# A change to a kernel

A Trainium2 kernel in raw Bass. Each change is traced through the code before it is run; then its result is given, and at the end why.

## The inputs

The reference program's inputs, by name, type and shape:

~~~text
x: float32 [32, 256, 128]
adj: float32 [32, 256, 256]
L0_gnn_epsilon: float32 []
L0_gnn_W1: float32 [128, 512]
L0_gnn_b1: float32 [512]
L0_gnn_rms_weight: float32 [512]
L0_gnn_W2: float32 [512, 128]
L0_gnn_b2: float32 [128]
L0_ffn_W_gat: float32 [128, 16]
L0_ffn_att_src: float32 [4, 4]
L0_ffn_att_dst: float32 [4, 4]
L0_ffn_b_gat: float32 [16]
L0_ffn_ln_gamma: float32 [16]
L0_ffn_ln_beta: float32 [16]
L0_ffn_W1: float32 [4, 128, 256]
L0_ffn_b1: float32 [4, 256]
L0_ffn_W2: float32 [4, 256, 128]
L0_ffn_b2: float32 [4, 128]
L0_ffn_edge_index: int32 [2, 524288]
~~~

## The kernel

This version passes the check below. Parts that the changes do not touch are left out, as marked.

~~~python
from contextlib import ExitStack
import concourse.bass as bass
from concourse import mybir
P = 128
GRAPHS, NODES, D = 32, 256, 128
H = 512
M = GRAPHS * NODES
TILES = M // P
EXPERTS, HEADS, F = 4, 4, 256
HK = HEADS * EXPERTS
EDGES = 524288
ECOLS = EDGES // P
ETILES = ECOLS + TILES
QUARTER = ECOLS // 4
ROW = 2 * HEADS + HK
OWN = M // P
# ... lines 17 to 21 left out
FULL_B, MID_B, KEEP_MID, KEEP_HIGH, OWNED = 3, 6, 64, 16, 384
MERGED = P * FULL_B + KEEP_MID + KEEP_HIGH + OWN
CHUNKS = OWNED // P
BATCH = 16
# ... lines 26 to 31 left out
LOW = -1e30
HC = H // P
FC = EXPERTS * F // P
GROUP, PAIR = 2 * P, 2
ARENA = 8 * OWNED * 2 + OWNED * ROW + 12 * OWNED
GROUPS = M // GROUP
KEPT = GROUPS // 4
EO = EXPERTS * D
PARTS = 4
PART_OWNERS, PART_TILES = P // PARTS, TILES // PARTS
BLOCK = 2
# ... lines 43 to 48 stand in the diff
          We1, be1, We2, be2, edges, out):
    fp32, i32, bf16 = mybir.dt.float32, mybir.dt.int32, mybir.dt.bfloat16
    ALU, ACT, AX = mybir.AluOpType, mybir.ActivationFunctionType, mybir.AxisListType
    ctx = ExitStack()
    with ctx:
        def sb(name, shape, dt=fp32):
            return ctx.enter_context(nc.sbuf_tensor("sb_" + name, shape, dt))
# ... lines 56 to 59 left out
        table = nc.dram_tensor("table", [M + 1, ROW], fp32, kind="Internal").ap()
        state = nc.dram_tensor("state", [M + 1, ROW], fp32, kind="Internal").ap()
        ident = sb("ident", [P, P])
        ones = sb("ones", [P, P])
        lower = sb("lower", [P, P])
        epsI = sb("epsI", [P, 4 * P])
        eps_c = sb("eps_c", [P, 1])
        w1 = sb("w1", [P, H])
# ... lines 68 to 74 stand in the diff
        bgat_r = sb("bgat_r", [P, HK])
        lng_r = sb("lng_r", [P, HK])
        lnb_r = sb("lnb_r", [P, HK])
# ... lines 78 to 86 stand in the diff
        lists = nc.dram_tensor("lists", [P * LIST, 1], i32, kind="Internal").ap()
        arena = sb("arena", [P, ARENA])
        def region(at):
# ... lines 90 to 136 left out
        marks = take([4, OWNED + 1])
        hot = [take([CHUNKS, OWN, BATCH], bf16) for _ in range(2)]
# ... lines 139 to 154 left out
        eo_back = [take([BLOCK_TILES, EO])] + [region(rows_at + k * CHUNKS * PART_OWNERS * ROW)([BLOCK_TILES, EO]) for k in range(PARTS - 1)]
# ... lines 156 to 182 left out
        chosen = epsI.rearrange("p (g c) -> p g c", g=PARTS)
# ... lines 184 to 207 left out
        agg = [late[:, k * part_words:(k + 1) * part_words].rearrange("p (t c) -> p t c", c=ROW) for k in range(2)]
        odd = [late[0:OWN, odd_at + k * part_words:odd_at + (k + 1) * part_words].rearrange("p (t c) -> p t c", c=ROW) for k in range(2)]
# ... lines 210 to 232 left out
        by_head = [iota_lo.rearrange("p a b -> p (a b)").bitcast(fp32)[:, k * OWNED:(k + 1) * OWNED] for k in range(2)]
        slow = [m[:, :].bitcast(fp32)[:, 0:TILES // 2 * ROW].rearrange("p (t c) -> p t c", c=ROW) for m in (far_lo, far_hi)]
# ... lines 235 to 237 left out
        sc = sb("sc", [P, TILES, EXPERTS])
        gates = sb("gates", [P, TILES, EXPERTS])
        ps_four = pb("four", [P, 4, 512])
        bank_T = ps_four[:, 0, :]
        bank_A = ps_four[:, 1, :]
        bank_O = ps_four[:, 2, :]
        bank_S = ps_four[:, 3, :]
        ps_H = pb("H", [P, 2, HC, NODES])
        ps_T = bank_T[:, :].rearrange("p (m n) -> p m n", m=2)
        ps_A, ps_Q = bank_A[:, 0:NODES], bank_A[:, NODES:NODES + 2]
        ps_O = bank_O[:, 0:2 * D].rearrange("p (u d) -> p u d", u=2)
        ps_B = bank_O[:, 2 * D:2 * D + 2 * ROW]
        ps_F = bank_O[:, 0:TILES]
        ps_R, ps_X = bank_S[:, 0:NODES], bank_S[:, NODES:2 * NODES]
# ... lines 252 to 258 stand in the diff
                 "idx_in_psum", "idx_done", "far_taken", "last_loaded", "terms_in_psum", "terms_ready",
                 "exp_in", "exp_done", "back_ready", "back_in_psum", "weights_back", "maxima_back", "vals_made",
                 "hots_built", "hi_ready", "rem_ready", "mid_ready", "lo_ready", "agg_in_psum", "agg_out",
                 "odd_moved", "diff_ready", "total_in_psum", "redo_ready",
                 "xn_ready", "adjT_in_psum", "adjT_ready", "aggT_in_psum", "aggT_ready", "h_in_psum",
                 "sq_ready", "ss_in_psum", "u_ready", "s_ready", "o_in_psum", "x1_ready", "x2n_ready",
# ... lines 265 to 274 stand in the diff
        tb_stored = [sem(f"tb_stored{p}") for p in range(2)]
        src_in, dst_in, state_in, row_stored = ([sem(f"{n}{p}") for p in range(2)]
# ... lines 277 to 280 left out
        eo_loaded = [sem(f"eo_loaded{k}") for k in range(PARTS)]
        rows_in = [sem(f"rows_in{g}") for g in range(PARTS)]
        odd_moved = [sem(f"odd_moved{g}") for g in range(PARTS)]
# ... lines 284 to 291 left out
        COUNTED_BEFORE, COUNT_STEPS = 58, 14
# ... lines 293 to 302 left out
        def some(eng, semaphore, value, most=GRAPHS):
            if not isinstance(value, int):
                eng.wait_ge(semaphore, value)
            elif value > 0:
                eng.wait_ge(semaphore, value if most is None else min(value, most))
# ... lines 308 to 310 left out
            return (i - p) // 2 if isinstance(i, int) else (i - p) >> 1
        def batch_rows(k):
# ... lines 313 to 322 stand in the diff
        def _(sp):
            for c in range(4):
                for k, m in enumerate((src, dst)):
                    sp.dma_start(m[:, c * QUARTER:(c + 1) * QUARTER],
                                 edges[k, :].rearrange("(p c) -> p c", p=P)[:, c * QUARTER:(c + 1) * QUARTER]).then_inc(quarter_loaded[c], 16)
            n = 0
            for to, of in (
# ... lines 330 to 341 stand in the diff
                (bgat_r[:, :], b_gat[None, :].to_broadcast([P, HK])),
                (lng_r[:, :], ln_g[None, :].to_broadcast([P, HK])),
                (lnb_r[:, :], ln_b[None, :].to_broadcast([P, HK])),
            ):
                with nc.allow_non_contiguous_dma(reason="small constants"):
                    sp.dma_start(to, of).then_inc(s["weights"], 16)
                n += 1
            assert n == 16
            def step(i, p):
                q = 1 - p
                if on(i, -2):
                    some(sp, x_loaded[p], 16 * half(i + 2, p), None)
                    sp.dma_start(xs[:, bass.ds(2 * (i + 2), 2), :], x_t[bass.ds(i + 2, 1), :, :, :][0]).then_inc(x_loaded[p], 16)
                if on(i, -1):
                    some(sp, s["adjT_in_psum"], i)
# ... lines 357 to 365 left out
            sp.dma_start(last_node[:, :], table[M - 1:M, :].to_broadcast([P, ROW])).then_inc(s["last_loaded"], 16)
# ... lines 367 to 372 left out
            def load(b):
                k = SLOT_OF[b]
                if turns(b) > 1:
                    sp.wait_ge(s["combined"], max(n for n in range(b) if SLOT_OF[n] == k) + 1)
                if k:
                    sp.wait_ge(s["agg_in_psum"], 2 * k)
                sp.dma_start(eo_back[k][:, :, :].rearrange("p (g k) c -> p g (k c)", g=BLOCK), out_b[b, :, :, :]).then_inc(eo_loaded[k], 16)
# ... lines 380 to 397 left out
            def rstore(g, n, signal):
                sp.dma_start(out_t[bass.ds(g, n), :, :, :].rearrange("g q u d -> q g u d"),
                             xs[:, bass.ds(PAIR * g, PAIR * n), :].rearrange("q (g u) d -> q g u d", g=n)).then_inc(signal, 16)
            loaded = 1
            for b in range(BLOCKS):
# ... lines 403 to 406 left out
                sp.wait_ge(s["combined"], b + 1)
                rstore(BLOCK * b, BLOCK, out_stored[1])
            assert loaded == BLOCKS
            for g in range(KEPT_TILES // PAIR):
                sp.wait_ge(s["combined"], BLOCKS + g + 1)
                rstore(GROUPS - KEPT + g, 1, out_stored[1])
            for g in range(KEPT - KEPT_TILES // PAIR):
                sp.wait_ge(s["others_combined"], PAIR * (g + 1))
                rstore(GROUPS - KEPT + KEPT_TILES // PAIR + g, 1, out_stored[0])
            sp.wait_ge(out_stored[0], 16 * (KEPT - KEPT_TILES // PAIR))
            sp.wait_ge(out_stored[1], 16 * (BLOCKS + KEPT_TILES // PAIR))
# ... lines 418 to 421 left out
        def _(pool):
            pool.memset(ident[:, :], 0.0).then_inc(s["const_a"], 1)
            pool.memset(ones[:, :], 1.0).then_inc(s["const_a"], 1)
            pool.wait_ge(s["const_a"], 2)
            pool.affine_select(out=ident[:, :], in_=ident[:, :], compare_op=ALU.not_equal, fill=1.0,
                               base=0, pattern=[[-1, P]], channel_multiplier=1).then_inc(s["pool_const"], 1)
            pool.affine_select(out=lower[:, :], in_=ones[:, :], compare_op=ALU.is_gt, fill=0.0,
                               base=0, pattern=[[-1, P]], channel_multiplier=1).then_inc(s["pool_const"], 1)
            pool.memset(zrow[:, :], 0.0).then_inc(s["zero_done"], 1)
            pool.memset(st0[:, 0:HEADS], LOW).then_inc(s["zero_done"], 1)
            pool.memset(st0[:, HEADS:ROW], 0.0).then_inc(s["zero_done"], 1)
            pool.iota(iota_lo[:, :, :], pattern=[[1, P], [0, FB]], base=0, channel_multiplier=0, allow_small_or_imprecise_dtypes=True).then_inc(s["iotas"], 1)
            pool.iota(iota_own[:, :], pattern=[[1, OWN]], base=0, channel_multiplier=0, allow_small_or_imprecise_dtypes=True).then_inc(s["iotas"], 1)
            pool.iota(owner_mid[:, :], pattern=[[-2, P]], base=-2 * (K_REAL // OWN) - 1, channel_multiplier=0, allow_small_or_imprecise_dtypes=True).then_inc(s["iotas"], 1)
            pool.iota(owner_low[:, :], pattern=[[0, 1]], base=K_REAL << 13, channel_multiplier=OWN << 13).then_inc(s["iotas"], 1)
            pool.iota(list_base[:, :], pattern=[[2 * LIST, P]], base=FOUND, channel_multiplier=0, allow_small_or_imprecise_dtypes=True).then_inc(s["iotas"], 1)
            pool.iota(self_keys[:, :], pattern=[[1 << 13, OWN]], base=(K_REAL << 13) + M - 1, channel_multiplier=OWN << 13).then_inc(s["iotas"], 1)
# ... lines 439 to 461 left out
            with pool.If(again > 0):
                pool.wait_ge(s["sorted_over"], 1)
                pool.iota(srcs[:, ECOLS:ETILES], pattern=[[P, TILES]], base=0, channel_multiplier=1).then_inc(s["iota_done"], 1)
                pool.iota(dsts[:, ECOLS:ETILES], pattern=[[P, TILES]], base=0, channel_multiplier=1).then_inc(s["iota_done"], 1)
# ... lines 466 to 485 left out
        def _(pe):
            pe.wait_ge(s["pool_const"], 2)
            pe.wait_ge(s["weights"], 16 * 16)
            def step(i, p):
# ... lines 490 to 509 left out
                if on(i, 1):
                    pe.wait_ge(s["aggT_ready"], i)
                    some(pe, s["u_ready"], i - 2)
                    for c in range(HC):
                        last = nc.tensor.matmul(ps_H[:, q, c, :], w1[:, c * P:(c + 1) * P], aggT[:, q, :], start=True, stop=True)
                    last.then_inc(s["h_in_psum"], 1)
                if on(i, 0):
                    pe.wait_ge(s["xn_ready"], i + 1)
                    pe.wait_ge(s["adjT_ready"], i + 1)
                    some(pe, s["aggT_ready"], i)
                    some(pe, s["ms_ready"], i + 3, None)
                    for mt in range(2):
                        last = nc.tensor.matmul(ps_A, xn[:, p, mt, :], adjT[:, p, mt, :],
                                                start=(mt == 0), stop=(mt == 1))
                    last.then_inc(s["aggT_in_psum"], 1)
                if on(i, 3):
# ... lines 526 to 536 stand in the diff
                    some(pe, s["x2nT_ready"], i - 4)
                    some(pe, s["rb_ready"], i - 2)
                    for u in range(2):
                        last = nc.tensor.matmul(ps_R[:, u * P:(u + 1) * P], root[:, 2 + u:3 + u].to_broadcast([P, P]),
                                                ident[:, :], start=True, stop=True)
                    last.then_inc(s["rb_in_psum"], 1)
                if on(i, 4):
                    pe.wait_ge(s["x2n_ready"], i - 3)
                    some(pe, s["x2nT_ready"], i - 4)
                    for u in range(2):
                        last = nc.tensor.transpose(ps_X[:, u * P:(u + 1) * P], x2n[:, p, u, :], ident[:, :])
                    last.then_inc(s["x2nT_in_psum"], 1)
                if on(i, 1):
                    pe.wait_ge(s["sq_ready"], i)
                    some(pe, s["ms_ready"], i + 3, None)
                    some(pe, s["aggT_ready"], i + 1)
                    for u in range(2):
                        for c in range(HC):
# ... lines 555 to 557 left out
                if isinstance(i, int) and i == COUNT_STEPS:
# ... lines 559 to 561 left out
                    nc.tensor.matmul(windows_bank, above[:, :], ident[:, :], start=True, stop=False)
                    nc.tensor.matmul(windows_bank, ones[0:1, :], list_base[:, :], start=False, stop=True).then_inc(s["above_in_psum"], 1)
            pe.wait_ge(s["iotas"], 6)
            piped(pe, step, COUNT_STEPS + 2)
            obank = [bank_T[:, :], bank_A[:, :]]
            def experts(g, p, outs):
                more = not isinstance(g, int) or g < GROUPS
                for k in range(PAIR):
                    if more:
                        for e in (2 * k, 2 * k + 1):
                            some(pe, s["hh_ready"], 4 * g + e - 3, None)
                            for c in range(2):
                                last = nc.tensor.matmul(halfH[e][:, c * GROUP:(c + 1) * GROUP], we1[:, e, c * P:(c + 1) * P],
                                                        x2nT[:, bass.ds(g * GROUP, GROUP)], start=True, stop=True)
                            last.then_inc(s["hh_in_psum"], 1)
# ... lines 577 to 584 stand in the diff
                        last.then_inc(s["eo_in_psum"], 1)
            def chunk_idx(c):
# ... lines 587 to 589 left out
                for k in range(2):
                    last = nc.tensor.transpose(idx_bank[c % 2][:, k * P:(k + 1) * P], turned[:, k, c * P:(c + 1) * P], ident[:, :])
                last.then_inc(s["idx_in_psum"], 1)
            pe.wait_ge(s["be2_ready"], 1)
            experts(0, 0, False)
            experts(1, 1, True)
            for first, past, c in IDX_AFTER:
                with pe.Fori(first, past) as j:
# ... lines 598 to 618 left out
            nc.tensor.matmul(bank_S[:, 0:1], ones[:, :], count[:, 3:4], start=True, stop=True).then_inc(s["total_in_psum"], 1)
            pe.wait_ge(s["redo_ready"], 1)
            again = pe.value_load(redo[0:1, 0:1], min_val=0, max_val=1)
            with pe.If(again > 0):
                def edge_tile(t, p, j):
                    pe.wait_ge(s["dstf_ready"], t + 1)
                    pe.wait_ge(src_in[p], 16 * j + 16)
                    nc.tensor.matmul(bank_T[:, 0:P], dstf[:, 0:1].to_broadcast([P, P]), ident[:, :], start=True, stop=True)
                    for h in range(HEADS):
                        last = nc.tensor.matmul(halfH[0][:, h * P:(h + 1) * P], srow[:, h:h + 1].to_broadcast([P, P]),
                                                ident[:, :], start=True, stop=True)
                    last.then_inc(s["as_in_psum"], 1)
                    pe.wait_ge(s["vals_ready"], t + 1)
                    nc.tensor.matmul(bank_S[:, 0:ACC], eq[:, :], vals[:, :], start=True, stop=True).then_inc(s["sum_in_psum"], 1)
                with pe.Fori(0, ETILES // 2) as j:
                    edge_tile(2 * j, 0, j)
                    edge_tile(2 * j + 1, 1, j)
# ... lines 636 to 649 stand in the diff
                    pe.wait_ge(s["by_head_ready"], 2 * g + k + 1)
# ... lines 651 to 656 stand in the diff
                        last = nc.tensor.transpose(obank[k][:, c * P:(c + 1) * P], soft[:, k, c * P:(c + 1) * P], ident[:, :])
                    last.then_inc(s["back_in_psum"], 1)
                for k in (2 * g, 2 * g + 1):
# ... lines 660 to 673 stand in the diff
                for e in range(EXPERTS):
                    nc.tensor.matmul(others_bank[n], ident[:, :], of[:, e * D:(e + 1) * D], start=(e == 0), stop=False)
                nc.tensor.matmul(others_bank[n], ident[:, :], xs[:, t, :], start=False, stop=True).then_inc(s["others_in_psum"], 1)
        @block.scalar
        def _(act):
            for c in range(4):
# ... lines 680 to 682 left out
                nc.scalar.activation(counted, valid[:, c, :], ACT.Identity, accum_out=valid_n[:, c:c + 1]).then_inc(s["valid_counted"], 1)
            act.wait_ge(s["owners_ready"], 1)
            act.wait_ge(s["iotas"], 6)
            def count_above(first, past):
                for o in range(first, past):
                    if o:
                        act.wait_ge(s["above_counted"], o)
                    nc.scalar.activation(sign_out, owner, ACT.Sign, bias=owner_mid[:, o:o + 1], scale=2.0,
# ... lines 691 to 697 left out
            def step(i, p):
# ... lines 699 to 705 left out
                if on(i, 0):
                    act.wait_ge(s["aggT_in_psum"], i + 1)
                    some(act, s["h_in_psum"], i - 1)
                    nc.scalar.activation(aggT[:, p, :], ps_A, ACT.Identity).then_inc(s["aggT_ready"], 1)
                if on(i, 2):
# ... lines 711 to 713 left out
                    nc.scalar.activation(rb[:, :], ps_R, ACT.Identity).then_inc(s["rb_ready"], 1)
                if on(i, 4):
# ... lines 716 to 718 left out
                    nc.scalar.activation(x2nT[:, bass.ds((i - 4) * NODES, NODES)], ps_X,
                                         ACT.Identity).then_inc(s["x2nT_ready"], 1)
# ... lines 721 to 726 left out
                if isinstance(i, int) and 0 <= i < COUNT_STEPS:
                    each = (P - COUNTED_BEFORE) // COUNT_STEPS
                    count_above(COUNTED_BEFORE + i * each, COUNTED_BEFORE + (i + 1) * each)
                if isinstance(i, int) and i == COUNT_STEPS:
                    act.wait_ge(s["above_in_psum"], 1)
                    nc.scalar.activation(window_at[:, :], windows_bank, ACT.Identity, scale=0.5).then_inc(s["windows_ready"], 1)
            piped(act, step, COUNT_STEPS + 2)
            obank = [bank_T[:, :], bank_A[:, :]]
            def evacuate(g, k, to):
                act.wait_ge(s["eo_in_psum"], PAIR * g + k + 1)
                nc.scalar.activation(to(g, k), obank[k], ACT.Identity).then_inc(s["eo_used"], 1)
# ... lines 738 to 741 left out
            def experts(g, p, to):
                some(act, s["eo_in_psum"], 2 * g - 2, None)
                for e in range(EXPERTS):
                    act.wait_ge(s["hh_in_psum"], 4 * g + e + 1)
                    for c in range(2):
                        last = nc.scalar.activation(hh[p][:, 2 * e + c, :], halfH[e][:, c * GROUP:(c + 1) * GROUP], ACT.Gelu,
                                                    bias=be1_c[:, 2 * e + c:2 * e + c + 1])
# ... lines 749 to 770 left out
                    nc.scalar.activation(small[:, 4:6, :], small[:, 2:4, :], ACT.Exp).then_inc(s["ee_ready"], 1)
            for p in range(2):
                act.wait_ge(eo_stored[p], 16 * (GROUPS - KEPT) // 2)
# ... lines 774 to 783 stand in the diff
            def mid(k):
                act.wait_ge(s["rem_ready"], k + 1)
                nc.scalar.activation(parts[k % 2][:, :, :, 1, :], batch_rows(k), ACT.Identity).then_inc(s["mid_ready"], 1)
            def back(g, k, first, signal):
# ... lines 788 to 800 stand in the diff
                back(g, 0, HEADS, "weights_back")
                act.wait_ge(s["maxima_back"], g + 1)
                act.wait_ge(s["vals_made"], g + 1)
                hi(2 * g)
# ... lines 805 to 810 stand in the diff
                    mark(g + 1)
                act.wait_ge(s["merge_in"], g + 1)
                nc.scalar.activation(agg[g % 2][:, :, 0:HEADS], agg[g % 2][:, :, 0:HEADS], ACT.Exp)
# ... lines 814 to 819 stand in the diff
                for e in range(EXPERTS):
                    at = slice(e * D, (e + 1) * D)
                    last = nc.scalar.activation(of[:, at], of[:, at], ACT.Identity, scale=gates[:, t, e:e + 1])
                last.then_inc(s["gated"], 1)
            def keep_sum(n):
                act.wait_ge(s["others_in_psum"], n + 1)
                nc.scalar.activation(xs[:, others[n][1], :], others_bank[n], ACT.Identity).then_inc(s["others_combined"], 1)
# ... lines 827 to 834 left out
        def _(dve):
# ... lines 836 to 857 left out
            def top(sources, outs, passes):
                for n in range(passes):
                    marks = []
# ... lines 861 to 864 left out
                    for x_, o, mark in zip(sources, outs, marks):
                        dve.wait_ge(s["sorted_"], mark)
# ... lines 867 to 891 left out
            def link1(ins):
                setup[0] += 1
                ins.then_inc(s["setup_chain"], 1)
                dve.wait_ge(s["setup_chain"], setup[0])
            dve.wait_ge(s["weights"], 16 * 16)
            dve.wait_ge(s["pool_const"], 2)
            link1(V.memset(epsI[:, :], 0.0))
            for k in (0, 3):
                link1(V.tensor_scalar(epsI[:, k * P:(k + 1) * P], ident[:, :], eps_c[:, 0:1], None, ALU.mult))
            for k in range(2):
                link1(V.tensor_tensor(watt[:, k, :], wcat[:, 2 * HEADS:ROW], att_r[:, k, :], ALU.mult))
# ... lines 903 to 913 stand in the diff
            def mean_var(k, n, src, stats, mvs):
                for u in range(2):
# ... lines 916 to 922 left out
            def rsqrt(name, v, y, w, scratch, count, fillers=()):
                n, fillers = [0], list(fillers)
                def chain(ins):
                    n[0] += 1
                    ins.then_inc(s[name], 1)
                    if fillers:
                        fillers.pop(0)()
# ... lines 930 to 944 left out
            def step(i, p):
                q = 1 - p
                peeled = isinstance(i, int)
                if on(i, 0):
# ... lines 949 to 951 left out
                    V.tensor_tensor(adjT[:, p, :, :].rearrange("p a b -> p (a b)"), bank_T[:, :], epsI[:, :], ALU.add).then_inc(s["adjT_ready"], 1)
                if on(i, -1):
                    if peeled:
                        dve.wait_ge(s["ln1_mv"], i + 2)
# ... lines 956 to 970 left out
                if on(i, -2):
# ... lines 972 to 975 left out
                    def aggregate():
                        alone(dve)
                        dve.wait_ge(s["ln1_stats"], i + 3)
                        V.bn_aggr(mv[:, p, 0, :], st[:, 0, :])
                    fillers += [load_stats,
                                lambda: V.bn_stats(st[:, 1, :], tiles(i + 2)[1]).then_inc(s["ln1_stats"], 1)]
                if on(i, -2):
                    fillers += [aggregate, lambda: V.bn_aggr(mv[:, p, 1, :], st[:, 1, :]).then_inc(s["ln1_mv"], 1)]
# ... lines 984 to 1005 left out
                if on(i, 3):
                    xg = xs[:, bass.ds(2 * (i - 3), 2), :]
                    dve.wait_ge(s["o_in_psum"], i - 2)
                    V.tensor_tensor(xg, xg, ps_O, ALU.add).then_inc(s["x1_ready"], 1)
# ... lines 1010 to 1042 left out
            for c in range(CHUNKS):
# ... lines 1044 to 1053 left out
                V.tensor_tensor(index[:, at], index[:, at].bitcast(i32), tmp[:, at], ALU.add).then_inc(s["own_ready"], 1)
# ... lines 1055 to 1060 left out
            V.reduce_sum(count[:, 0:1], empty, AX.X).then_inc(s["marks_made"], 1)
# ... lines 1062 to 1073 left out
            def hot_block(b, k):
# ... lines 1075 to 1077 left out
                V.tensor_tensor(hot_hi[k], far_hi[:, bass.ds(b * FB, FB)].unsqueeze(1).to_broadcast([P, OWN, FB]),
                                iota_lo[:, 0:OWN, :], ALU.is_equal).then_inc(s["hot_built"], 1)
# ... lines 1080 to 1092 left out
            V.tensor_scalar(count[:, 3:4], count[:, 3:4], float(OWN - OWNED), None, ALU.add).then_inc(s["diff_ready"], 1)
# ... lines 1094 to 1097 left out
            V.tensor_scalar(redo[:, :], bank_S[:, 0:1], 0.5, None, ALU.is_gt).then_inc(s["redo_ready"], 1)
# ... lines 1099 to 1108 left out
            with dve.If(again > 0):
# ... lines 1110 to 1117 left out
                dve.wait_ge(s["iota_done"], 2)
                LINKS = 11
                def edge_tile(t, p, j):
                    k = [0]
                    def chain(ins):
                        k[0] += 1
                        ins.then_inc(s["edge_chain"], 1)
                        dve.wait_ge(s["edge_chain"], LINKS * t + k[0])
# ... lines 1126 to 1131 left out
                    V.tensor_scalar(eq[:, :], bank_T[:, 0:P], dstf[:, 0:1], None, ALU.is_equal).then_inc(s["eq_ready"], 1)
# ... lines 1133 to 1144 left out
                    V.tensor_tensor(small[:, 3, :], strow[:, 0:HEADS], newrow[:, 0:HEADS], ALU.subtract).then_inc(s["mnew_ready"], 1)
# ... lines 1146 to 1151 left out
                    V.tensor_tensor(vals[:, HEADS:ACC].rearrange("p (h k) -> p h k", h=HEADS),
                                    srow[:, 2 * HEADS:ROW].rearrange("p (h k) -> p h k", h=HEADS),
                                    small[:, 4, :].unsqueeze(2).to_broadcast([P, HEADS, EXPERTS]), ALU.mult).then_inc(s["vals_ready"], 1)
# ... lines 1155 to 1184 left out
            def weights(g):
                dve.wait_ge(s["marks_ready"], g + 1)
# ... lines 1187 to 1195 left out
                V.tensor_tensor(a_s, a_s, w0, ALU.add)
                slink(V.tensor_tensor(w1_, w1_, w0, ALU.add))
                V.scalar_tensor_tensor(a_s, a_s, 0.2, a_s, ALU.mult, ALU.max)
                slink(V.scalar_tensor_tensor(w1_, w1_, 0.2, w1_, ALU.mult, ALU.max))
                V.tensor_tensor(a_s, a_s, w1_, ALU.subtract).then_inc(s["exp_in"], 1)
                V.tensor_tensor(a_d, w1_, self_x, ALU.mult).then_inc(s["back_ready"], 1)
            def values(g):
                dve.wait_ge(s["weights_back"], g + 1)
                for h in range(HEADS):
                    at = slice(2 * HEADS + h * EXPERTS, 2 * HEADS + (h + 1) * EXPERTS)
                    last = V.tensor_tensor(rows[:, g, :, :, at], rows[:, g, :, :, at],
                                           rows[:, g, :, :, HEADS + h].unsqueeze(3).to_broadcast([P, CHUNKS, PART_OWNERS, EXPERTS]), ALU.mult)
                last.then_inc(s["vals_made"], 1)
            def remainder(k):
                dve.wait_ge(s["hi_ready"], k + 1)
                V.tensor_tensor(batch_rows(k), batch_rows(k), parts[k % 2][:, :, :, 0, :], ALU.subtract).then_inc(s["rem_ready"], 1)
            def lowest(k):
                dve.wait_ge(s["mid_ready"], k + 1)
# ... lines 1214 to 1224 stand in the diff
                new_m, fe, NH = part_tiles(a_dst, g), part_tiles(far_e, g), [P, PART_TILES, HEADS]
                dve.wait_ge(odd_moved[g], 16)
                dve.wait_ge(s["agg_out"], 2 * g + 2)
                slink(V.tensor_tensor(new_m, old_m, fe, ALU.max))
                V.tensor_tensor(old_m, old_m, new_m, ALU.subtract)
                V.tensor_tensor(fe, fe, new_m, ALU.subtract).then_inc(s["merge_in"], 1)
                dve.wait_ge(s["merge_exp"], g + 1)
                V.tensor_tensor(den_n, den_n, old_m, ALU.mult)
                slink(V.tensor_tensor(fe, fe, part_tiles(far, g).unsqueeze(2).to_broadcast(NH), ALU.mult))
                for h in range(HEADS):
                    at = slice(h * EXPERTS, (h + 1) * EXPERTS)
                    V.tensor_tensor(acc_n[:, :, at], acc_n[:, :, at], old_m[:, :, h].unsqueeze(2).to_broadcast([P, PART_TILES, EXPERTS]), ALU.mult)
                    last = V.tensor_tensor(gf[:, :, at], fe[:, :, h].unsqueeze(2).to_broadcast([P, PART_TILES, EXPERTS]),
                                           far_h[:, at].unsqueeze(1).to_broadcast([P, PART_TILES, EXPERTS]), ALU.mult)
                slink(last)
                slink(V.tensor_tensor(den_n, den_n, fe, ALU.add))
                slink(V.tensor_tensor(acc_n, acc_n, gf[:, :, :], ALU.add))
                whole = agg[g % 2]
                slow_g = slow[g // 2][:, g % 2 * PART_TILES:(g % 2 + 1) * PART_TILES, :]
                slink(V.scalar_tensor_tensor(whole, whole, keep[:, 0:1], slow_g, ALU.mult, ALU.add))
            gates_n = [0]
            def glink(ins):
                gates_n[0] += 1
                ins.then_inc(s["gate_chain"], 1)
                dve.wait_ge(s["gate_chain"], gates_n[0])
# ... lines 1250 to 1254 left out
            def gating(g):
# ... lines 1256 to 1274 left out
                glink(V.tensor_tensor(gf[:, :, :], gf[:, :, :], over(lnb_r[:, :], T16, 1), ALU.add))
                glink(V.reduce_sum(sc_g, gf[:, :, :].rearrange("p t (h k) -> p t k h", h=HEADS), AX.X))
                glink(V.tensor_scalar(sc_g, sc_g, 1.0 / HEADS, None, ALU.mult))
                beaten = gw[:, :, 0:12].rearrange("p t (e f) -> p t e f", e=EXPERTS)
                for f in range(EXPERTS):
                    for e in range(f + 1, EXPERTS):
# ... lines 1281 to 1283 left out
                cnt = gf[:, :, 0:EXPERTS]
                glink(V.reduce_sum(cnt, beaten, AX.X))
                glink(V.tensor_scalar(cnt, cnt, 1.5, None, ALU.is_lt))
                glink(V.reduce_max(mean, sc_g, AX.X))
                V.tensor_tensor(sc_g, sc_g, over(mean, [P, PART_TILES, EXPERTS], 2), ALU.subtract).then_inc(s["gates_e"], 1)
                dve.wait_ge(s["gates_exp"], g + 1)
                glink(V.tensor_tensor(gates_g, gates_g, cnt, ALU.mult))
                glink(V.reduce_sum(mean, gates_g, AX.X))
                glink(V.reciprocal(mean, mean))
# ... lines 1293 to 1334 stand in the diff
                        if e:
                            dve.wait_ge(s["comb_chain"], base + (e - 1) * n + u + 1)
                        last = V.scalar_tensor_tensor(row, eo_kept[:, first + u, e * D:(e + 1) * D],
                                                      gates[:, TILES - PAIR * KEPT + first + u, e:e + 1], row, ALU.mult, ALU.add)
                        if e < EXPERTS - 1:
                            last.then_inc(s["comb_chain"], 1)
                        elif u % PAIR:
                            last.then_inc(s["combined"], 1)
# ... lines 1343 to 1365 left out
~~~

## The check

Each version is built for the chip and then run in the instruction-level simulator with its race detector on. The run must end, and the outputs must be finite and agree with the reference within bounds. A version can fail by a data race, a semaphore race, a deadlock, NaN or inf, wrong values, a read of memory that it has not written, or a refusal by the build. The simulator fills memory that was never written with NaN and refuses most reads of bytes that still belong to an earlier tile.

## Change 1, to the kernel above

~~~diff
--- before.py
+++ after.py
@@ -43,6 +43,7 @@
 BLOCK_TILES = BLOCK * PAIR
 BLOCKS = (GROUPS - KEPT) // BLOCK
 PART_BLOCKS = BLOCKS // (PARTS - 1)
+PER_BANK = 6
 SLOT_OF = (0, 1, 0, 1, 0, 1, 2, 0, 1, 2, 3, 0)
 KEPT_TILES = 10
 def build(nc, x, adj, eps, W1, b1, rms_w, W2, b2, W_gat, att_src, att_dst, b_gat, ln_g, ln_b,
@@ -68,7 +69,8 @@
         b1_c = sb("b1_c", [P, HC])
         rms_c = sb("rms_c", [P, HC])
         w2 = sb("w2", [P, HC, D])
-        b2_r = sb("b2_r", [1, D])
+        b2_r = sb("b2_r", [3, D])
+        b2_parts = sb("b2_parts", [3, 3, D], bf16)
         wcat = sb("wcat", [P, ROW])
         watt = sb("watt", [P, 2, HK])
         att_r = sb("att_r", [P, 2, HK])
@@ -78,9 +80,9 @@
         we1 = sb("we1", [P, EXPERTS, F])
         be1_c = sb("be1_c", [P, FC])
         we2 = sb("we2", [P, FC, D])
-        be2_r = sb("be2_r", [1, EO])
-        be2_parts = sb("be2_parts", [1, 3, EO], bf16)
-        ones_row = sb("ones_row", [1, P], bf16)
+        be2_r = sb("be2_r", [3, EO])
+        be2_parts = sb("be2_parts", [3, 3, EO], bf16)
+        ones_rows = sb("ones_rows", [3, P], bf16)
         xs = sb("xs", [P, TILES, D])
         x2nT = sb("x2nT", [P, M])
         outputs = nc.dram_tensor("outputs", [(GROUPS - KEPT) * P, PAIR * EO], fp32, kind="Internal").ap()
@@ -252,7 +254,9 @@
         windows_bank = bank_O[:, 2 * D + 2 * ROW:2 * D + 2 * ROW + P]
         idx_bank = [bank_S[:, 0:2 * P], bank_S[:, 2 * P:4 * P]]
         halfH = [ps_H[:, k, 2 * j:2 * j + 2, :].rearrange("p a b -> p (a b)") for k in range(2) for j in range(2)]
-        sums = [ps_H[:, :, :, :].rearrange("p a b n -> p (a b n)").rearrange("p (g w) -> p g w", g=4), ps_four[:, :, :]]
+        sums = [ps_H[:, :, :, :].rearrange("p a b n -> p (a b n)").rearrange("p (g w) -> p g w", g=4)[:, 0:3, :], ps_four[:, 0:3, :]]
+        marks_bank = [halfH[2], bank_O[:, :]]
+        block_bank = [bank_S[:, :], halfH[3]]
         banks = [bank_T[:, :], bank_A[:, :]] + halfH + [bank_O[:, :], bank_S[:, :]]
         names = ["valid_ready", "valid_counted", "prep", "sorted_", "sent_ready", "owners_ready", "above_counted", "above_in_psum", "windows_ready", "list_pad", "iotas", "hot_built",
                  "hot_used", "far_added", "merge_in", "merge_exp", "lists_stored", "windows_in", "own_prep", "marks_made", "marks_in_psum", "marks_ready", "by_head_ready", "rows_cleared", "slow_zero", "own_ready",
@@ -265,10 +269,10 @@
                  "x2nT_in_psum", "x2nT_ready", "tb_in_psum", "tb_ready", "weights", "const_a", "wcat_ready",
                  "state_init", "pool_const", "edges_loaded", "edges_ready", "sorted_over", "idx_ready", "dstf_ready",
                  "eq_ready", "as_in_psum", "mnew_ready", "ee_ready", "vals_ready", "sum_in_psum", "newrow_ready",
-                 "setup_chain", "be2_ready", "idx_out", "edge_chain", "gate_chain", "comb_chain", "ln1_stats", "ln1_mv", "ln2_stats",
+                 "setup_chain", "be2_ready", "b2_ready", "idx_out", "edge_chain", "gate_chain", "comb_chain", "ln1_stats", "ln1_mv", "ln2_stats",
                  "ln2_mv", "ms_ready", "newton", "root_ready", "rb_in_psum", "rb_ready", "gate_newton", "agg_in",
                  "gates_e", "gates_exp", "gates_ready", "hh_in_psum", "hh_ready", "eo_in_psum", "eo_used",
-                 "combined", "others_combined", "others_in_psum", "gated", "iota_done", "zero_done"]
+                 "scaled", "block_in_psum", "combined", "others_combined", "others_in_psum", "gated", "iota_done", "zero_done"]
         s = {n: sem(n) for n in names}
         x_loaded = [sem(f"x_loaded{p}") for p in range(2)]
         adj_loaded = [sem(f"adj_loaded{p}") for p in range(2)]
@@ -313,10 +317,15 @@
             return rows[:, k // 2, :, k % 2 * BATCH:(k % 2 + 1) * BATCH, :]
         def turns(b):
             return sum(SLOT_OF[n] == SLOT_OF[b] for n in range(b + 1))
+        def blocks_in(g):
+            if not g:
+                return [], []
+            of = [PART_BLOCKS * (g - 1) + b for b in range(PART_BLOCKS)]
+            return (of[:1], of[1:]) if g < PARTS - 1 else (of[:2], of[2:])
         def part_tiles(m, g):
             return m[:, g * PART_TILES:(g + 1) * PART_TILES]
         others = [(eo_kept[:, t, :], TILES - PAIR * KEPT + t) for t in range(KEPT_TILES, PAIR * KEPT)]
-        others_bank = [bank_T[:, 0:D], bank_A[:, 0:D]] + [h[:, 0:D] for h in halfH]
+        others_bank = [b_[:, 0:D] for b_ in (bank_T, bank_A, bank_O, halfH[0], halfH[1], halfH[2])]
         assert len(others) == len(others_bank)
         block = ctx.enter_context(nc.Block())
         @block.sync
@@ -330,12 +339,12 @@
                 (w1[:, :], W1), (b1_c[:, :], b1.rearrange("(c p) -> p c", p=P)),
                 (rms_c[:, :], rms_w.rearrange("(c p) -> p c", p=P)),
                 (w2[:, :, :], W2.rearrange("(c p) d -> p c d", p=P)),
-                (b2_r[:, :], b2[None, :]),
+                (b2_r[:, :], b2[None, :].to_broadcast([3, D])),
                 (eps_c[:, :], eps[None, :].to_broadcast([P, 1])),
                 (we1[:, :, :], We1.rearrange("e d f -> d e f")),
                 (be1_c[:, :], be1.rearrange("e (c p) -> p (e c)", p=P)),
                 (we2[:, :, :], We2.rearrange("e (c p) d -> p (e c) d", p=P)),
-                (be2_r[:, :], be2.rearrange("e d -> (e d)")[None, :]),
+                (be2_r[:, :], be2.rearrange("e d -> (e d)")[None, :].to_broadcast([3, EO])),
                 (wcat[:, 2 * HEADS:ROW], W_gat),
                 (att_r[:, 0, :], att_src.rearrange("h k -> (h k)")[None, :].to_broadcast([P, HK])),
                 (att_r[:, 1, :], att_dst.rearrange("h k -> (h k)")[None, :].to_broadcast([P, HK])),
@@ -526,11 +535,12 @@
                     pe.wait_ge(s["s_ready"], i - 2)
                     some(pe, s["x1_ready"], i - 3)
                     some(pe, s["tb_ready"], i - 4)
+                    pe.wait_ge(s["b2_ready"], 1)
+                    nc.tensor.matmul(ps_O, ones_rows[:, :], b2_parts[:, 2, :].unsqueeze(1).to_broadcast([3, 2, D]), start=True, stop=False)
                     for nt in range(2):
-                        nc.tensor.matmul(ps_O[:, nt, :], ones[0:1, :], b2_r[:, :], start=True, stop=False)
                         for c in range(HC):
                             last = nc.tensor.matmul(ps_O[:, nt, :], ss[:, q, c, nt * P:(nt + 1) * P], w2[:, c, :],
-                                                    start=False, stop=(c == HC - 1))
+                                                    start=False, stop=(nt == 1 and c == HC - 1))
                     last.then_inc(s["o_in_psum"], 1)
                 if on(i, 2):
                     pe.wait_ge(s["root_ready"], i + 2)
@@ -577,8 +587,7 @@
                     if outs:
                         pe.wait_ge(s["hh_ready"], 4 * g)
                         some(pe, s["eo_used"], 2 * (g - 1) + k - 1, None)
-                        for part in range(3):
-                            nc.tensor.matmul(obank[k], ones_row[:, :], be2_parts[:, part, :], start=(part == 0), stop=False)
+                        nc.tensor.matmul(obank[k], ones_rows[:, :], be2_parts[:, 2, :], start=True, stop=False)
                         for j in range(FC):
                             last = nc.tensor.matmul(obank[k][:, (j // 2) * D:(j // 2 + 1) * D], hh[1 - p][:, j, k * P:(k + 1) * P],
                                                     we2[:, j, :], start=False, stop=(j == FC - 1))
@@ -636,14 +645,23 @@
                 pe.wait_ge(s["rows_cleared"], 1)
             def mark(g):
                 if g:
-                    pe.wait_ge(s["agg_out"], 2 * g - 1)
+                    pe.wait_ge(s["agg_out"], 2 * g)
                     pe.wait_ge(s["marks_ready"], g)
                 for k, m in enumerate((self_, empty)):
-                    last = nc.tensor.matmul(halfH[2 + k][:, 0:OWNED], chosen[:, g, :], m, start=True, stop=True)
+                    last = nc.tensor.matmul(marks_bank[k][:, 0:OWNED], chosen[:, g, :], m, start=True, stop=True)
                 last.then_inc(s["marks_in_psum"], 1)
+            def block_sum(b):
+                pe.wait_ge(s["scaled"], b + 1)
+                some(pe, s["combined"], b - 1, None)
+                of = eo_back[SLOT_OF[b]]
+                for e in range(EXPERTS):
+                    last = nc.tensor.matmul(block_bank[b % 2], ident[:, :], of[:, :, e * D:(e + 1) * D],
+                                            start=(e == 0), stop=(e == EXPERTS - 1))
+                last.then_inc(s["block_in_psum"], 1)
             pe.wait_ge(s["marks_made"], 1)
             mark(0)
             for g in range(PARTS):
+                early, late_ = blocks_in(g)
                 if g:
                     pe.wait_ge(s["agg_out"], 2 * g)
                 for k in range(2):
@@ -651,6 +669,8 @@
                     for c in range(CHUNKS):
                         last = nc.tensor.transpose(halfH[k][:, c * P:(c + 1) * P], by_head[k][:, c * P:(c + 1) * P], ident[:, :])
                     last.then_inc(s["terms_in_psum"], 1)
+                for b in early:
+                    block_sum(b)
                 for k, ready in ((1, "back_ready"), (0, "exp_done")):
                     pe.wait_ge(s[ready], g + 1)
                     for c in range(CHUNKS):
@@ -660,14 +680,16 @@
                     pe.wait_ge(s["hots_built"], k + 1)
                     pe.wait_ge(s["lo_ready"], k + 1)
                     for b in range(BATCH):
-                        at = b % 4 * 3 * ROW
+                        at = b % PER_BANK * 3 * ROW
                         for c in range(CHUNKS):
-                            last = nc.tensor.matmul(sums[k % 2][0:OWN, b // 4, at:at + 3 * ROW], hot[k % 2][:, c, :, b],
+                            last = nc.tensor.matmul(sums[k % 2][0:OWN, b // PER_BANK, at:at + 3 * ROW], hot[k % 2][:, c, :, b],
                                                     parts[k % 2][:, c, b, :, :].rearrange("p s v -> p (s v)"),
                                                     start=(c == 0), stop=(c == CHUNKS - 1))
                     last.then_inc(s["agg_in_psum"], 1)
                 if g + 1 < PARTS:
                     mark(g + 1)
+                for b in late_:
+                    block_sum(b)
             pe.wait_ge(s["agg_out"], 2 * PARTS)
             for n, (of, t) in enumerate(others):
                 pe.wait_ge(s["gated"], n + 1)
@@ -774,10 +796,10 @@
             def mark(g):
                 act.wait_ge(s["marks_in_psum"], g + 1)
                 some(act, s["back_ready"], g, None)
-                nc.scalar.activation(marks[:, 0, 0:OWNED], halfH[2][:, 0:OWNED], ACT.Identity)
-                nc.scalar.activation(marks[:, 1, 0:OWNED], halfH[2][:, 0:OWNED], ACT.Identity, bias=ones[:, 0:1], scale=-1.0)
-                nc.scalar.activation(marks[:, 2, 0:OWNED], halfH[2][:, 0:OWNED], ACT.Identity, scale=LOW)
-                nc.scalar.activation(marks[:, 3, 0:OWNED], halfH[3][:, 0:OWNED], ACT.Identity, scale=LOW).then_inc(s["marks_ready"], 1)
+                nc.scalar.activation(marks[:, 0, 0:OWNED], marks_bank[0][:, 0:OWNED], ACT.Identity)
+                nc.scalar.activation(marks[:, 1, 0:OWNED], marks_bank[0][:, 0:OWNED], ACT.Identity, bias=ones[:, 0:1], scale=-1.0)
+                nc.scalar.activation(marks[:, 2, 0:OWNED], marks_bank[0][:, 0:OWNED], ACT.Identity, scale=LOW)
+                nc.scalar.activation(marks[:, 3, 0:OWNED], marks_bank[1][:, 0:OWNED], ACT.Identity, scale=LOW).then_inc(s["marks_ready"], 1)
             def hi(k):
                 some(act, s["agg_in_psum"], k - 1, None)
                 nc.scalar.activation(parts[k % 2][:, :, :, 0, :], batch_rows(k), ACT.Identity).then_inc(s["hi_ready"], 1)
@@ -788,13 +810,31 @@
                 act.wait_ge(s["back_in_psum"], 2 * g + (1 if k else 2))
                 nc.scalar.activation(rows[:, g, :, :, first:first + HEADS].rearrange("p c o h -> p c h o"),
                                      obank[k][:, 0:OWNED].rearrange("p (c h o) -> p c h o", c=CHUNKS, h=HEADS), ACT.Identity).then_inc(s[signal], 1)
-            mark(0)
-            for g in range(PARTS):
+            def scale_block(b):
+                act.wait_ge(s["gates_ready"], b // PART_BLOCKS + 1)
+                act.wait_ge(eo_loaded[SLOT_OF[b]], 16 * turns(b))
+                for u in range(BLOCK_TILES):
+                    for e in range(EXPERTS):
+                        of = eo_back[SLOT_OF[b]][:, u, e * D:(e + 1) * D]
+                        last = nc.scalar.activation(of, of, ACT.Identity, scale=gates[:, b * BLOCK_TILES + u, e:e + 1])
+                last.then_inc(s["scaled"], 1)
+            def by_heads(g):
                 act.wait_ge(rows_in[g], 16 * CHUNKS * PART_OWNERS)
                 for k in range(2):
                     some(act, s["terms_in_psum"], 2 * (g - 1) + k + 1, None)
                     nc.scalar.activation(by_head[k].rearrange("p (c h o) -> p c h o", c=CHUNKS, h=HEADS),
                                          rows[:, g, :, :, k * HEADS:(k + 1) * HEADS].rearrange("p c o h -> p c h o"), ACT.Identity).then_inc(s["by_head_ready"], 1)
+            mark(0)
+            for g in range(PARTS):
+                early, late_ = blocks_in(g)
+                if g < PARTS - 1:
+                    by_heads(g)
+                    for b in early:
+                        scale_block(b)
+                else:
+                    for b in early:
+                        scale_block(b)
+                    by_heads(g)
                 act.wait_ge(s["exp_in"], g + 1)
                 nc.scalar.activation(soft[:, 0, :], soft[:, 0, :], ACT.Exp).then_inc(s["exp_done"], 1)
                 back(g, 1, 0, "maxima_back")
@@ -805,6 +845,8 @@
                 hi(2 * g + 1)
                 mid(2 * g)
                 mid(2 * g + 1)
+                for b in late_[:2]:
+                    scale_block(b)
                 act.wait_ge(s["agg_out"], 2 * g + 2)
                 act.dma_start(agg[g % 2][OWN:P, :, :], odd[g % 2][:, :, :]).then_inc(odd_moved[g], 16)
                 if g + 1 < PARTS:
@@ -814,6 +856,8 @@
                 nc.scalar.activation(part_tiles(far_e, g), part_tiles(far_e, g), ACT.Exp).then_inc(s["merge_exp"], 1)
                 act.wait_ge(s["gates_e"], g + 1)
                 nc.scalar.activation(part_tiles(gates, g), part_tiles(sc, g), ACT.Exp).then_inc(s["gates_exp"], 1)
+                for b in late_[2:]:
+                    scale_block(b)
             act.wait_ge(s["gates_ready"], PARTS)
             def gate(n):
                 of, t = others[n]
@@ -903,11 +947,16 @@
                 V.reduce_sum(wcat[:, k * HEADS:(k + 1) * HEADS],
                              watt[:, k, :].rearrange("p (h k) -> p h k", h=HEADS), AX.X).then_inc(s["wcat_ready"], 1)
             link1(V.memset(var[:, :], 1.0))
-            V.memset(ones_row[:, :], 1.0)
-            for k in range(2):
-                link1(V.tensor_copy(be2_parts[:, k, :], be2_r[:, :]))
-                link1(V.tensor_tensor(be2_r[:, :], be2_r[:, :], be2_parts[:, k, :], ALU.subtract))
-            V.tensor_copy(be2_parts[:, 2, :], be2_r[:, :]).then_inc(s["be2_ready"], 1)
+            V.memset(ones_rows[:, :], 1.0)
+            def stack(of, to):
+                for k in range(2):
+                    link1(V.tensor_copy(to[:, k, :], of[:, :]))
+                    link1(V.tensor_tensor(of[:, :], of[:, :], to[:, k, :], ALU.subtract))
+                link1(V.tensor_scalar(to[:, 2, :], to[:, 0, :], ident[0:3, 0:1], None, ALU.mult))
+                link1(V.scalar_tensor_tensor(to[:, 2, :], to[:, 1, :], ident[0:3, 1:2], to[:, 2, :], ALU.mult, ALU.add))
+                return V.scalar_tensor_tensor(to[:, 2, :], of[:, :], ident[0:3, 2:3], to[:, 2, :], ALU.mult, ALU.add)
+            stack(b2_r, b2_parts).then_inc(s["b2_ready"], 1)
+            stack(be2_r, be2_parts).then_inc(s["be2_ready"], 1)
             def link(name, value, ins):
                 ins.then_inc(s[name], 1)
                 dve.wait_ge(s[name], value)
@@ -1214,11 +1263,12 @@
                 V.tensor_tensor(parts[k % 2][:, :, :, 2, :], batch_rows(k), parts[k % 2][:, :, :, 1, :], ALU.subtract).then_inc(s["lo_ready"], 1)
             def take_bank(k):
                 dve.wait_ge(s["agg_in_psum"], k + 1)
-                by_part = sums[k % 2][0:OWN, :, 0:4 * 3 * ROW].rearrange("p g (t u s v) -> p g t u s v", u=2, s=3, v=ROW)
-                tiles_ = slice(BATCH // 2 * (k % 2), BATCH // 2 * (k % 2 + 1))
-                outs = [m[k // 2 % 2][0:OWN, tiles_, :].rearrange("p (g t) v -> p g t v", g=4) for m in (agg, odd)]
-                for u, o in enumerate(outs):
-                    last = V.reduce_sum(o, by_part[:, :, :, u, :, :].rearrange("p g t s v -> p g t v s"), AX.X)
+                for first, past, each in ((0, 2, PER_BANK), (2, 3, BATCH - 2 * PER_BANK)):
+                    by_bank = sums[k % 2][0:OWN, first:past, 0:each * 3 * ROW].rearrange("p g (t u s v) -> p g t u s v", u=2, s=3, v=ROW)
+                    at = BATCH // 2 * (k % 2) + first * PER_BANK // 2
+                    for u, m in enumerate((agg, odd)):
+                        o = m[k // 2 % 2][0:OWN, at:at + (past - first) * each // 2, :].rearrange("p (g t) v -> p g t v", g=past - first)
+                        last = V.reduce_sum(o, by_bank[:, :, :, u, :, :].rearrange("p g t s v -> p g t v s"), AX.X)
                 last.then_inc(s["agg_out"], 1)
             def merge(g):
                 old_m, den_n, acc_n = agg[g % 2][:, :, 0:HEADS], agg[g % 2][:, :, HEADS:2 * HEADS], agg[g % 2][:, :, 2 * HEADS:ROW]
@@ -1293,42 +1343,35 @@
                 V.tensor_tensor(gates_g, gates_g, over(mean, [P, PART_TILES, EXPERTS], 2), ALU.mult).then_inc(s["gates_ready"], 1)
                 dve.wait_ge(s["gates_ready"], g + 1)
             def combine(b):
-                first = b * BLOCK_TILES
-                of = eo_back[SLOT_OF[b]]
-                dve.wait_ge(eo_loaded[SLOT_OF[b]], 16 * turns(b))
-                for e in range(EXPERTS):
-                    for u in range(BLOCK_TILES):
-                        row = xs[:, first + u, :]
-                        if e:
-                            dve.wait_ge(s["comb_chain"], (b * (EXPERTS - 1) + e - 1) * BLOCK_TILES + u + 1)
-                        last = V.scalar_tensor_tensor(row, of[:, u, e * D:(e + 1) * D], gates[:, first + u, e:e + 1],
-                                                      row, ALU.mult, ALU.add)
-                        if e < EXPERTS - 1:
-                            last.then_inc(s["comb_chain"], 1)
-                last.then_inc(s["combined"], 1)
+                dve.wait_ge(s["block_in_psum"], b + 1)
+                to = xs[:, b * BLOCK_TILES:(b + 1) * BLOCK_TILES, :]
+                V.tensor_tensor(to, to, block_bank[b % 2].rearrange("p (t d) -> p t d", t=BLOCK_TILES), ALU.add).then_inc(s["combined"], 1)
             for g in range(PARTS):
-                before = [PART_BLOCKS * (g - 1) + b for b in range(PART_BLOCKS)] if g else []
+                early, late_ = blocks_in(g)
                 hots_of(2 * g)
                 hots_of(2 * g + 1)
                 if g == PARTS - 1:
-                    combine(before.pop(0))
-                    combine(before.pop(0))
+                    for b in early:
+                        combine(b)
                 weights(g)
                 values(g)
                 remainder(2 * g)
                 remainder(2 * g + 1)
                 lowest(2 * g)
                 lowest(2 * g + 1)
-                for b in before[:len(before) // 2]:
-                    combine(b)
+                if g < PARTS - 1:
+                    for b in early:
+                        combine(b)
                 take_bank(2 * g)
                 take_bank(2 * g + 1)
-                for b in before[len(before) // 2:]:
+                merge(g)
+                for b in late_[:1]:
                     combine(b)
-                merge(g)
                 gating(g)
+                for b in late_[1:]:
+                    combine(b)
             def combine_kept(first, n):
-                base = BLOCKS * (EXPERTS - 1) * BLOCK_TILES + (EXPERTS - 1) * first
+                base = (EXPERTS - 1) * first
                 for e in range(EXPERTS):
                     for u in range(n):
                         row = xs[:, TILES - PAIR * KEPT + first + u, :]
~~~

### Trace

1. Inventory, in diff order.
- `PER_BANK = 6`.
- `b2_r` and `be2_r` grow to 3 partitions. `b2_parts` [3,3,D] bf16 is new, `be2_parts` has 3 partitions, and `ones_rows` replaces `ones_row`.
- `sums` shrinks to three banks each. `marks_bank` (H2, O) and `block_bank` (S, H3) are new.
- Semaphores `b2_ready`, `scaled` and `block_in_psum` are added.
- `blocks_in` is added and `others_bank` takes `bank_O` in place of `halfH[3]`.
- The bias DMAs broadcast to 3 rows.
- PE: one bias matmul for `ps_O`, one for `obank`, a stronger wait in `mark`, a new `block_sum`, and new sum addressing.
- ACT: `mark` reads the new banks; `scale_block` and `by_heads` are added, with a new order.
- DVE: `stack`, `take_bank` in two passes, `combine` reading PSUM, a new order, and a new `base` in `combine_kept`.

2. Does `stack` give the right three rows? After two rounds, `to[:,0]` and `to[:,1]` hold the high and middle parts and `of` holds the remainder, on all three partitions. Multiplying by `ident[0:3, 0:1]` leaves the high part in row 0. The next instruction adds the middle part in row 1, and the last adds the remainder in row 2. Every other product is zero. Each dependent pair is joined by `link1`, and the last instruction carries `b2_ready` or `be2_ready`. `ident` is covered by `dve.wait_ge(s["pool_const"], 2)`, and `b2_r` by `weights` at 256 (`n == 16` still holds). `ones_rows` is set before both signals on the in-order DVE queue. A ones matmul with K=3 therefore sums the three parts. The values hold, and all operands start at partition 0.

3. The `ps_O` bias. The output is [P,2,D] and the moving operand is [3,2,D], 256 columns in one bank. `start=True` clears the bank's bits once, then sets them on both halves, and each half accumulates with `start=False`. The earlier `ps_B` content keeps its data because only bits are cleared. Only the last matmul has `stop`; the Trainium skill (PSUM) says the last flag has no observable effect, and `experts` likewise stops only on its last slice. The wait `b2_ready` is met in DVE setup, before any step.

4. Sum geometry. ROW = 8+16 = 24, so one `b` takes 72 words. Six take 432 of 512. b = 0..5 go to bank 0, 6..11 to bank 1, 12..15 to bank 2 (288 words). In `take_bank`, pass one has each = 6, t = 3, g = 2, outputs `at` to `at+6` with at = 8*(k%2). Pass two has each = 4, t = 2, outputs `at+6` to `at+8`. Tile b = 7 sits in bank 1 at t = 0, u = 1, so it is row 3 of `odd`; 7//2 = 3 agrees. b = 15 gives row 6+1 = 7, which agrees. Each group in a bank finishes its three chunks before the next `start`, so no cleared bit hurts an open group.

5. Banks. `sums[0]` is H0, H1, H2; `sums[1]` is T, A, O. Could `mark(g)` overwrite H2 or O while `take_bank` reads? It now waits `agg_out` 2g, which covers both k = 2g-2 and k = 2g-1. Could sums 2g overwrite marks before ACT reads them? `lo_ready` follows `weights(g)`, which waits `marks_ready` g+1. By-head transposes use H0/H1 and back transposes T/A, after `agg_out` 2g at the loop head. These close.

6. `mark(0)` now writes bank O, where `ps_F` lives. The reader of `ps_F` is not printed. On PE, `mark(0)` follows the wait for `redo_ready` and later `marks_made`. If the read comes before `redo_ready` on DVE, it is ordered. The deciding lines are left out; this stays a residual doubt.

7. `block_sum(b)`: block 0 to S, block 1 to H3, block 2 to S. PE waits `combined` b-1: block 2 needs 1, so block 0 has been read; block 11 needs 10, so block 9 has been read. Nothing else printed in the loop uses S or H3. `total_in_psum` uses S earlier, and DVE has read it before `gates_ready`, on which `scaled` depends. Output is 512 columns; the moving operand is 4x128 = 512, one bank. The shapes differ in rank (2-D against 3-D) but agree in count; no printed rule refuses that. `ident` times four scaled expert slices gives the weighted sum, and DVE adds it to `xs` with one PSUM input. The value equals the old chain's up to rounding.

8. Who protects `eo_back`? ACT waits `eo_loaded` at 16*turns, scales in place and increments `scaled`. PE reads, then DVE increments `combined`. The reload in `load` waits `combined` for the slot's last block, so it also follows the PE read. Slots 1..3 also wait `agg_in_psum` 2k. A slot needs 4*512 = 2048 words and a part of `rows` has 3*32*24 = 2304. Each gate column is ready by `b // 4 + 1`.

9. Deadlock by hand. `blocks_in` gives g=1: [0],[1,2,3]; g=2: [4],[5,6,7]; g=3: [8,9],[10,11].
- g=1: ACT scales 0 after `gates_ready` 1, which `gating(0)` gives. PE sums it after the by-head transposes, which is what `weights(1)` needs. DVE combines 0 after `lowest(3)`, whose `mid_ready` ACT has given. ACT then scales 1 and 2. Block 2 (slot 0) needs `combined` 1, already reachable. ACT proceeds to `agg_out` 4, which DVE gives without blocks 1 or 2.
- PE issues `mark(2)` before `block_sum(1)`. DVE combines 1 after `merge(1)`, whose `merge_exp` precedes ACT's scale of 3. Block 3 (slot 1) needs `combined` 2, and DVE reaches it before `gating(1)`, so ACT's wait on `gates_e` also ends. Then 3 is scaled, summed and combined.

10. Later trips. g=2: block 4 needs `combined` 3, met at the end of g=1. Block 6 (slot 2) needs `agg_in_psum` 4. Block 7 (slot 0) needs `combined` 5, met before `take_bank(4)`. g=3: blocks 8 and 9 need `combined` 6 and 7, and ACT scales them before `by_heads(3)`. PE waits for by-head, then sums both, while DVE waits in `combine(8)`; nothing ACT needs lies behind it. Block 11 (slot 0) needs 8. SP's look-ahead lines are left out; with one block ahead, load 11 needs `combined` 10, which the early 8 and 9 supply, and load 6 needs 5. No cycle appears.

11. Tail. `others` has 6 entries and six banks, all outside S and H3, written after `agg_out` 8. `comb_chain` no longer counts blocks, so `base = (EXPERTS - 1) * first` starts from 0, correct. `combined` still rises once per block, in order 0..11, matching SP. SBUF growth is 768 bytes per partition for `b2_parts`; the total cannot be formed.

12. Weighing: no printed line yields a fault. The riskiest new access is the in-place scaling with PE reading the slot while SP may reload it; it closes by `sp.wait_ge(s["combined"], ...)` after `block_in_psum`. Remaining doubts are the unseen `ps_F` reader and the rank mismatch in `block_sum`. A pass is expected.

Verdict before the run: it passes the check (chance of passing: 77 in 100).

### Result

The version passed the check. It also gave the right result on a Trainium2 chip.

## Why change 1 passed

A near version failed with a data race:

~~~text
PsumBankConflict: PSUM bank conflict (core 0): PE WRITE(ps_H) and the earlier DVE READ(ps_H) both use PSUM bank 7, partitions 0-31, and nothing orders them: the earlier instruction is DVE instruction #2537 and engine PE is only synchronized with DVE instructions through #2536.
Prior Instruction I-8207 : DVE TensorTensor wait:S[block_in_psum]>=12 out=[dt.float32@sb_xs_set+5632:[[8192, 128], [1, 512]]] in=[dt.float32@sb_xs_set+5632:[[8192, 128], [1, 512]], dt.float32@ps_H_set+1536:[[2048, 128], [1, 512]]] op=AluOpType.add  update:S[combined]++1
[cut]
~~~

From that version to this one:

~~~diff
--- before.py
+++ after.py
@@ -326,5 +326,5 @@
             return m[:, g * PART_TILES:(g + 1) * PART_TILES]
         others = [(eo_kept[:, t, :], TILES - PAIR * KEPT + t) for t in range(KEPT_TILES, PAIR * KEPT)]
-        others_bank = [bank_T[:, 0:D], bank_A[:, 0:D]] + [h[:, 0:D] for h in halfH]
+        others_bank = [b_[:, 0:D] for b_ in (bank_T, bank_A, bank_O, halfH[0], halfH[1], halfH[2])]
         assert len(others) == len(others_bank)
         block = ctx.enter_context(nc.Block())
~~~

The tail is where this could most easily have broken. `block_sum(11)` writes `block_bank[1]`, which is `halfH[3]`. DVE then reads it in `combine(11)`. PE's last wait for that side is `some(pe, s["combined"], b - 1, None)`, which at b = 11 asks for 10 and so covers only blocks 0 to 9. Before the `others` matmuls PE waits for `agg_out` 8, but DVE issues `combine(10)` and `combine(11)` after `take_bank(7)`. The `gated` wait adds more: ACT gives it after `gates_ready` 4, which DVE signals in `gating(3)`, after `combine(10)` and before `combine(11)`. The read of block 10 is therefore ordered before those matmuls, and the read of block 11 is not.

The passing version puts them in `bank_T, bank_A, bank_O, halfH[0], halfH[1], halfH[2]`. These are the six banks of `sums`, whose last DVE reads `agg_out` 8 covers. S and H3 are left alone.

The near version kept `[h[:, 0:D] for h in halfH]`, so its sixth entry was H3. The message shows the DVE read waiting `block_in_psum` >= 12, at `sb_xs_set+5632` (tile 44, the first of block 11) and `ps_H_set+1536`, against a PE write to bank 7. PE is synchronized only through the instruction before it. The code gives the missing edge. The Trainium skill (PSUM) gives the rule: two engines on one bank and quadrant must be ordered, even at different addresses.

The trace in hindsight. Step 11 decided it: "all outside S and H3, written after `agg_out` 8". It is right, but does not say that PE never waits for the read of block 11; step 7 held the needed count, "block 11 needs 10". Step 12 named the reload of `eo_back` as the riskiest access and left out the tail, where the near version broke.

Step 6 rested on the unprinted reader of `ps_F`, and step 10 guessed SP's look-ahead ("with one block ahead"). The pass settles both for this check, as it does the rank doubt of step 7 and the space sum left open in step 11.

To carry over. When a change gives PSUM banks to a new producer and reader pair, find the last read of each bank and check that whatever reuses it after the loop waits for that read, since a wait lagging by two does not by itself cover the last two reads, and here another wait covered only the first of them.
